# A change to a kernel

A Trainium2 kernel in raw Bass. Each change is traced through the code before it is run; then its result is given, and at the end why.

## The inputs

The reference program's inputs, by name, type and shape:

~~~text
L0_attn_x: float32 [2, 1024, 128]
L0_attn_Wq: float32 [128, 128]
L0_attn_bq: float32 [128]
L0_attn_Wk: float32 [128, 128]
L0_attn_bk: float32 [128]
L0_attn_Wv: float32 [128, 128]
L0_attn_bv: float32 [128]
L0_attn_Wa: float32 [16, 128]
L0_attn_ba: float32 [16]
L0_attn_Wb: float32 [16, 128]
L0_attn_bb: float32 [16]
L0_attn_conv_q: float32 [128, 1, 4]
L0_attn_conv_k: float32 [128, 1, 4]
L0_attn_conv_v: float32 [128, 1, 4]
L0_attn_Wo: float32 [128, 128]
L0_attn_bo: float32 [128]
L0_ffn_w_gate: float32 [352, 128]
L0_ffn_w_up: float32 [352, 128]
L0_ffn_w_down: float32 [128, 352]
L1_attn_Wqkv: float32 [128, 384]
L1_attn_bqkv: float32 [384]
L1_attn_Wproj: float32 [128, 128]
L1_attn_bproj: float32 [128]
L1_ffn_gate_w: float32 [128, 8]
L1_ffn_sh_gate: float32 [128, 256]
L1_ffn_sh_up: float32 [128, 256]
L1_ffn_sh_down: float32 [256, 128]
L1_ffn_rt_gate: float32 [8, 128, 256]
L1_ffn_rt_up: float32 [8, 128, 256]
L1_ffn_rt_down: float32 [8, 256, 128]
~~~

## The kernel

This version passes the check below. Parts that the changes do not touch are left out, as marked.

~~~python
import concourse.bass as bass
from concourse import mybir
from contextlib import ExitStack
F32 = mybir.dt.float32
BF16 = mybir.dt.bfloat16
I32 = mybir.dt.int32
ALU = mybir.AluOpType
ACT = mybir.ActivationFunctionType
AX = mybir.AxisListType
BATCH, SEQ, D = 2, 1024, 128
TOKENS = BATCH * SEQ
P = 128
TILES = TOKENS // P
BANK = 512
# ... lines 15 to 22 left out
SLOTS = TILES + EXPERTS - 1
def wait(eng, sem, value):
    if not isinstance(value, int) or value > 0:
        eng.wait_ge(sem, value)
class Chain:
    def __init__(self, eng, sem):
        self.eng, self.sem, self.n = eng, sem, 0
    def mark(self, instruction):
        instruction.then_inc(self.sem, 1)
        self.n += 1
        return self.n
    def link(self, instruction):
        self.mark(instruction)
        self.eng.wait_ge(self.sem, self.n)
class Kernel:
    def __init__(self, nc, ctx):
        self.nc, self.ctx, self.stage = nc, ctx, 0
        self.x = self.sb("residual", [P, TILES, D])
        self.stats = self.sb("ln_stats", [P, TILES, 6])
        self.eps = self.sb("ln_eps", [P, 1])
        self.ident = self.sb("ident", [P, P])
        self.stage_sems = None
        self.s_ident = self.sem("s_ident")
# ... lines 46 to 52 left out
    def sb(self, name, shape, dt=F32, ctx=None):
        return (ctx or self.ctx).enter_context(self.nc.sbuf_tensor(name, shape, dt))
    def ps(self, name, shape, dt=F32, ctx=None):
        return (ctx or self.ctx).enter_context(self.nc.psum_tensor(name, shape, dt))
    def sem(self, name):
        if self.stage_sems is None:
            return self.ctx.enter_context(self.nc.semaphore(name))
        self.stage_sems.append(self.nc.alloc_semaphore(name=name))
        return self.stage_sems[-1]
    def in_stage(self, stage, *args):
        self.stage_sems = []
        stage(self, *args)
        self.nc.clear_and_free_semaphores(self.stage_sems)
        self.nc.all_engine_barrier()
        self.stage_sems = None
LN_STEPS = 7
def keep_busy(k, bank, count):
    for _ in range(count):
        k.nc.tensor.matmul(bank, k.ident[:, :], k.ident[:, :].unsqueeze(1).to_broadcast([P, BANK // P, P]), start=True, stop=True)
class Norm:
    def __init__(self, k, tag, ctx, xn=None):
        self.k, self.nc = k, k.nc
        self.stats = k.stats
        self.tmp = k.sb(f"ln_tmp{tag}", [P, 5, TILES], ctx=ctx)
        self.mean = k.sb(f"mean{tag}", [P, TILES], ctx=ctx)
        self.rstd = k.sb(f"rstd{tag}", [P, TILES], ctx=ctx)
        self.std = k.sb(f"std{tag}", [P, TILES], ctx=ctx)
        self.xn = xn if xn is not None else k.sb(f"xn{tag}", [P, TILES, D], ctx=ctx)
        self.s_var = k.sem(f"s_var{tag}")
        self.s_std = k.sem(f"s_std{tag}")
        self.s_rstd = k.sem(f"s_rstd{tag}")
        self.s_xn = k.sem(f"s_xn{tag}")
    def on_vector_stats(self, ch):
# ... lines 86 to 91 left out
        nc.vector.scalar_tensor_tensor(tmp[:, 4, :], tmp[:, 3, :], D / 4, tmp[:, 2, :], ALU.mult, ALU.add).then_inc(self.s_var, 1)
    def on_scalar(self, act):
        act.preload_act_table(ACT.Sqrt)
        act.wait_ge(self.s_var, 1)
        self.nc.scalar.activation(self.std[:, :], self.tmp[:, 4, :], ACT.Sqrt, bias=self.k.eps[:, 0:1], scale=1.0 / D).then_inc(self.s_std, 1)
# ... lines 97 to 99 left out
    def on_vector_apply(self, dve, at=0, count=TILES):
        dve.wait_ge(self.s_rstd, 1)
        for t in range(at, at + count):
            self.nc.vector.tensor_scalar(self.xn[:, t, :], self.k.x[:, t, :], self.mean[:, t:t + 1],
                                         self.rstd[:, t:t + 1], ALU.subtract, ALU.mult).then_inc(self.s_xn, 1)
class Quant:
    LINKS = 6
    SCALED = 4
    def __init__(self, k, tag, width, ctx, spare=None):
        self.nc, self.w, self.nb = k.nc, width, width // QBLOCK
        small = spare if spare is not None else k.sb(f"q_small{tag}", [P, 2 * self.nb], ctx=ctx)[:, :]
        self.amax, self.inv = small[:, 0:self.nb], small[:, self.nb:2 * self.nb]
        self.scale = k.sb(f"q_scale{tag}", [P, 2, self.nb], ctx=ctx)
        self.xs = k.sb(f"q_xs{tag}", [P, width], ctx=ctx)
        self.magic = k.sb(f"q_magic{tag}", [P, 2, width], ctx=ctx)
        self.y = k.sb(f"q_y{tag}", [P, 2, width], ctx=ctx)
# ... lines 116 to 119 left out
    def on_vector(self, ch, src, slot, s_y):
# ... lines 121 to 127 left out
        nc.vector.scalar_tensor_tensor(self.y[:, slot, :], xs, ONE_BELOW, magic, ALU.mult, ALU.add).then_inc(s_y, 1)
    def on_gpsimd_round(self, slot, at=slice(None)):
# ... lines 130 to 137 left out
class Prepare:
    WIDTH = 6 * D + FF
    def __init__(self, k, a, delta, gu, ctx):
        self.k, self.nc, self.a, self.delta = k, k.nc, a, delta
        self.raw = k.sb("w_raw", [P, self.WIDTH], ctx=ctx)
        self.quantised = k.sb("w_quantised", [P, self.WIDTH], ctx=ctx)
        self.q = Quant(k, "w", self.WIDTH, ctx)
        self.turned = [gu[:, 0, 0], gu[:, 0, 1], gu[:, 1, 0]]
        (self.s_x, self.s_w, self.s_dve, self.s_y, self.s_round, self.s_wq, self.s_tp, self.s_ready) = (
            k.sem(n) for n in ("s_x", "s_w", "s_wdve", "s_wy", "s_wround", "s_wq", "s_wtp", "s_wready"))
    def on_sync(self, sp):
        raw, a = self.raw, self.a
        sp.dma_start(raw[:, 6 * D:], a["w_down"]).then_inc(self.s_w, 16)
        for m, w in enumerate((a["w_gate"], a["w_up"])):
            sp.dma_start(raw[:, (3 * m) * D:(3 * m + 2) * D].rearrange("p (t c) -> p t c", t=2),
                         w[0:2 * P, :].rearrange("(t p) c -> p t c", p=P)).then_inc(self.s_w, 16)
            sp.dma_start(raw[0:FF - 2 * P, (3 * m + 2) * D:(3 * m + 3) * D], w[2 * P:FF, :]).then_inc(self.s_w, 16)
        sp.dma_start(self.k.x[:, :, :], a["x"].rearrange("b (t p) c -> p (b t) c", p=P)).then_inc(self.s_x, 16)
        self.delta.on_sync(sp, a)
        sp.wait_ge(self.delta.s_w, 16 * self.delta.LOADS)
# ... lines 158 to 168 left out
    def on_vector(self, dve):
# ... lines 170 to 174 left out
        dve.wait_ge(self.s_w, 5 * 16)
# ... lines 176 to 186 left out
        ins.then_inc(self.s_tp, 1)
    def on_scalar(self, act):
        nc, k = self.nc, self.k
        act.wait_ge(self.s_tp, 1)
        for m in range(2):
            nc.scalar.copy(k.gu_wT[:, m * FF:(m + 1) * FF], self.turned[m][:, 0:FF])
# ... lines 193 to 199 stand in the diff
    XG = 4
    XTILES = TILES // XG
    XAFTER = {1: 3}
    with ExitStack() as ctx:
        W2 = 2 * FF
        ln = Norm(k, tag, ctx)
# ... lines 206 to 217 left out
        names = ("s_ldve", "s_xdve", "s_xy", "s_xround", "s_xq", "s_xtp", "s_xqT", "s_gu", "s_silu", "s_h", "s_hdve", "s_hy",
                 "s_hround", "s_hq", "s_htp", "s_hqT", "s_yd", "s_res")
        (s_ldve, s_xdve, s_xy, s_xround, s_xq, s_xtp, s_xqT, s_gu, s_silu, s_h, s_hdve, s_hy, s_hround, s_hq, s_tp, s_hqT,
         s_yd, s_res) = (k.sem(f"{n}{tag}") for n in names)
        with nc.Block() as block:
            if prepare:
                @block.sync
                def _(sp):
                    prepare.on_sync(sp)
            if moe:
# ... lines 228 to 233 stand in the diff
                def quantise_x(g):
                    wait(dve, ln.s_xn, (g + 1) * XTILES)
                    wait(dve, s_xq, g - 1)
                    qx.on_vector(chx, ln.xn[:, g * XTILES:(g + 1) * XTILES, :].rearrange("p t c -> p (t c)"), g % 2, s_xy)
                def quantise_h(j):
                    dve.wait_ge(s_silu, j + 1)
                    nc.vector.tensor_tensor(h[:, :, :], silu[:, :, :], gu[:, :, 1, 0:FF], ALU.mult).then_inc(s_h, 1)
                    dve.wait_ge(s_h, j + 1)
                    wait(dve, s_hq, j - 1)
# ... lines 243 to 245 left out
                own = Chain(dve, s_ldve)
# ... lines 247 to 266 left out
            def _(pool):
                def finish_x(g):
# ... lines 269 to 271 left out
                    wait(pool, s_xtp, g - 1)
                    qx.on_gpsimd_scale(xq[:, g % 2, :], g % 2).then_inc(s_xq, 1)
                def finish_h(j):
# ... lines 275 to 277 left out
                    wait(pool, s_tp, j)
# ... lines 279 to 297 left out
            def _(pe):
                def turn_x(g, evicted):
                    pe.wait_ge(s_xq, g + 1)
                    wait(pe, s_hqT, evicted)
                    wait(pe, s_xqT, g - 1)
# ... lines 303 to 305 left out
                def gate_up(j):
                    pe.wait_ge(s_xqT, j // 2 + 1)
                    wait(pe, s_h, j)
# ... lines 309 to 315 left out
                def turn_h(j):
                    pe.wait_ge(s_hq, j + 1)
                    pe.wait_ge(s_xqT, XG if j > 1 else XG - 1)
                    wait(pe, s_hqT, j)
# ... lines 320 to 323 left out
                def residual(j):
                    wait(pe, s_res, j - 1)
# ... lines 326 to 336 left out
                def turn_last(s):
                    pe.wait_ge(s_hq, PAIRS + s)
                    wait(pe, s_hqT, LAST)
# ... lines 340 to 379 left out
            def _(act):
                def columns(g):
                    act.wait_ge(s_xtp, g + 1)
                    nc.scalar.copy(xqT[:, g * XTILES * P:(g + 1) * XTILES * P], tp[:, g % 2, :]).then_inc(s_xqT, 1)
                def gate(j):
                    act.wait_ge(s_gu, j + 1)
                    wait(act, s_h, j)
                    nc.scalar.activation(silu[:, :, :], gu[:, :, 0, 0:FF], ACT.Silu).then_inc(s_silu, 1)
                def residual(j):
                    act.wait_ge(s_yd, j + 1)
                    nc.scalar.copy(k.x[:, 2 * j:2 * j + 2, :].rearrange("p t c -> p (t c)"), y[:, j % 2, 0:2 * D]).then_inc(s_res, 1)
                def hidden_columns(j):
                    act.wait_ge(s_tp, j + 1)
                    wait(act, s_yd, j)
                    nc.scalar.copy(hqT[:, :, 0:2, :].rearrange("p s t c -> p s (t c)"), tp[:, :, 0:2 * P])
                    nc.scalar.copy(hqT[0:KT[2][1], :, 2, :], tp[0:KT[2][1], :, 2 * P:3 * P]).then_inc(s_hqT, 1)
# ... lines 396 to 415 left out
                for s in range(2):
                    act.wait_ge(s_tp, PAIRS + s)
                    nc.scalar.copy(hqT[:, s, 0:2, :].rearrange("p s c -> p (s c)"), tp[:, s, 0:2 * P])
                    nc.scalar.copy(hqT[0:KT[2][1], s, 2, :], tp[0:KT[2][1], s, 2 * P:3 * P]).then_inc(s_hqT, 1)
                    act.wait_ge(s_yd, PAIRS + s)
                    nc.scalar.copy(k.x[:, 2 * LAST + s, :], y[:, 1 - s, 0:D]).then_inc(s_res, 1)
HEADS = 16
DH = D // HEADS
# ... lines 424 to 426 left out
NC = BATCH * CHUNKS
PAIRS = CHUNK // 2
NORM_EPS = 1e-6
class Delta:
    def __init__(self, k, ctx):
        self.k, self.nc = k, k.nc
        self.same_head = k.sb("same_head", [P, P], ctx=ctx)
        self.channel = k.sb("channel", [P, DH], ctx=ctx)
        self.ones = k.sb("ones", [P, 1], ctx=ctx)
        self.pick = k.sb("pick", [P, DH, P], ctx=ctx)
        self.place = k.sb("place", [P, DH, P], ctx=ctx)
        self.wT = k.sb("d_wT", [P, 3, P], ctx=ctx)
        self.gT = k.sb("d_gT", [P, 2, HEADS], ctx=ctx)
        self.bias = k.sb("d_bias", [P, 5], ctx=ctx)
        self.taps = k.sb("d_taps", [P, 3, TAPS], ctx=ctx)
        self.woT = k.sb("d_woT", [P, P], ctx=ctx)
        self.bo = k.sb("d_bo", [P, P], ctx=ctx)
        self.q_norm = k.sb("d_q_norm", [P, 2, TILES], ctx=ctx)
        self.q_scale = k.sb("d_q_scale", [P, TILES], ctx=ctx)
        self.s_mask, self.s_maskv, self.s_w = k.sem("s_mask"), k.sem("s_maskv"), k.sem("s_dw")
        self.LOADS = 15
    def on_sync(self, sp, w):
        for m, name in enumerate("qkv"):
            sp.dma_start(self.wT[:, m, :], w[f"w{name}T"]).then_inc(self.s_w, 16)
            sp.dma_start(self.bias[:, m:m + 1], w[f"b{name}"]).then_inc(self.s_w, 16)
            sp.dma_start(self.taps[:, m, :], w[f"conv_{name}"]).then_inc(self.s_w, 16)
        for m, name in enumerate("ab"):
            sp.dma_start(self.gT[:, m, :], w[f"w{name}T"]).then_inc(self.s_w, 16)
            sp.dma_start(self.bias[:, 3 + m:4 + m], w[f"b{name}"]).then_inc(self.s_w, 16)
        sp.dma_start(self.woT[:, :], w["woT"]).then_inc(self.s_w, 16)
        sp.dma_start(self.bo[:, :], w["bo"].to_broadcast([P, P])).then_inc(self.s_w, 16)
    def on_gpsimd(self, pool):
# ... lines 459 to 464 left out
        nc.gpsimd.affine_select(out=heads(self.same_head), in_=heads(self.same_head), compare_op=ALU.is_ge, fill=0.0, base=0,
                                pattern=[[-DH, HEADS], [0, DH]], channel_multiplier=1).then_inc(self.s_mask, 1)
        pool.wait_ge(self.s_mask, 3)
        nc.gpsimd.affine_select(out=heads(self.same_head), in_=heads(self.same_head), compare_op=ALU.is_ge, fill=0.0,
                                base=DH - 1, pattern=[[DH, HEADS], [0, DH]], channel_multiplier=-1).then_inc(self.s_mask, 1)
# ... lines 470 to 482 left out
def delta_attention(k, delta):
    with ExitStack() as ctx:
# ... lines 485 to 497 left out
        with ExitStack() as inner:
# ... lines 499 to 503 left out
            first = k.sb("first", [P, PAIRS, DH, NC], ctx=inner)
# ... lines 505 to 510 left out
def delta_front(k, delta, kT, decay, nab, bv, qpad, qdiag, xnT):
# ... lines 512 to 521 left out
    with ExitStack() as ctx:
# ... lines 523 to 535 left out
        ps = k.ps("proj", [P, 4, BANK], ctx=ctx)
# ... lines 537 to 542 left out
        with nc.Block() as block:
# ... lines 544 to 619 left out
            def _(act):
# ... lines 621 to 623 left out
                def projected(n):
# ... lines 625 to 627 left out
                    nc.scalar.activation(pad[m][:, b, LEAD + o:LEAD + o + BANK], ps[:, n % 4, :], ACT.Silu,
                                         bias=delta.bias[:, m:m + 1]).then_inc(s_used, 1)
# ... lines 630 to 727 left out
def delta_scan(k, delta, hist, qT, kT, decay, nab, bv, s1, qpad, qdiag, xnT):
# ... lines 729 to 735 left out
    with ExitStack() as ctx:
# ... lines 737 to 754 left out
        s_prod, s_sum, s_u, s_y, s_w, s_o1, s_o2, s_dec, s_added, s_state, s_kept = (
# ... lines 756 to 767 left out
        with nc.Block() as block:
# ... lines 769 to 898 left out
            def _(dve):
# ... lines 900 to 905 left out
                def weights(kind, p):
# ... lines 907 to 956 left out
def delta_starts(k, delta, hist, first, qT, qa, decay, s1, qw, z, zT, za, zw, spare):
    nc = k.nc
    LAST = PAIRS - 1
    RING = 4
# ... lines 961 to 968 left out
        S = k.sb("S", [P, 2, BATCH, P], ctx=ctx)
# ... lines 970 to 1071 left out
    at = slice(c * BANK // CHUNK, (c + 1) * BANK // CHUNK)
    return (zT[:, :, at].rearrange("p t n -> p n t"), z[:, c * BANK:(c + 1) * BANK].rearrange("p (n t) -> p n t", t=CHUNK))
def z_scaled(pool, k, zT, za, zw, decay, w1, c):
    at = slice(c * BANK // CHUNK, (c + 1) * BANK // CHUNK)
    first = lambda ap: ap[:, :, :].rearrange("p (q t) n -> p q t n", t=2)[:, :, 0, at]
    return (k.nc.gpsimd.tensor_tensor(za[:, :, at], first(zT), first(decay), ALU.mult),
            k.nc.gpsimd.tensor_tensor(zw[:, :, at], first(zT), w1[:, 1, :, at], ALU.mult))
EARLY_Z = (0, 2)
LATE_Z = (1, 3)
def delta_out(k, delta, hist, first, z, kT, decay, w1, qw, zT, za, zw, oT, spare):
# ... lines 1082 to 1086 left out
    ORDER = EARLY_Z + LATE_Z
# ... lines 1088 to 1091 left out
        through = k.sb("through", [P, 2, LAST, DH, PERB], ctx=ctx)
# ... lines 1093 to 1193 left out
class Moe:
    def __init__(self, k, ctx):
        self.router = k.sb("m_router", [P, EXPERTS], ctx=ctx)
        self.shared_gu = k.sb("m_shared_gu", [P, 2, INNER], ctx=ctx)
        self.shared_down = k.sb("m_shared_down", [P, HALVES, D], ctx=ctx)
        self.gu = k.sb("m_gu", [P, EXPERTS, 2 * INNER], ctx=ctx)
        self.down = k.sb("m_down", [P, EXPERTS, HALVES * D], ctx=ctx)
        self.not_yet = k.sb("m_not_yet", [P, P], ctx=ctx)
        self.going = k.sb("m_going", [P, EXPERTS, TILES], ctx=ctx)
        self.ones = k.sb("m_ones", [P, P], ctx=ctx)
        self.falling = k.sb("m_falling", [P, EXPERTS], ctx=ctx)
        self.full = k.sb("m_full", [P, TILES], ctx=ctx)
        self.slot = k.sb("m_slot", [P, SLOTS], ctx=ctx)
        self.edge = k.sb("m_edge", [P, SLOTS], ctx=ctx)
        self.lane = k.sb("m_lane", [P, P], ctx=ctx)
        self.spare = k.sb("m_spare", [P, SLOTS], ctx=ctx)
        self.next = k.sb("m_next", [P, 1], ctx=ctx)
        self.s_w, self.s_c = k.sem("s_mw"), k.sem("s_mc")
        self.LOADS = 7
    def on_sync(self, k, sp, w):
        sp.dma_start(self.router[:, :], w["gate_w"]).then_inc(self.s_w, 16)
        sp.dma_start(self.shared_gu[:, 0, :], w["sh_gate"]).then_inc(self.s_w, 16)
        sp.dma_start(self.shared_gu[:, 1, :], w["sh_up"]).then_inc(self.s_w, 16)
        sp.dma_start(self.shared_down[:, :, :], w["sh_down"].rearrange("(t p) c -> p t c", p=P)).then_inc(self.s_w, 16)
        for m, name in enumerate(("rt_gate", "rt_up")):
            sp.dma_start(self.gu[:, :, m * INNER:(m + 1) * INNER], w[name].rearrange("e p i -> p e i")).then_inc(self.s_w, 16)
        sp.dma_start(self.down[:, :, :].rearrange("p e (t c) -> p e t c", c=D),
                     w["rt_down"].rearrange("e (t p) c -> p e t c", p=P)).then_inc(self.s_w, 16)
# ... lines 1222 to 1236 left out
def moe_ffn(k, moe, rows_dram, result_dram, tag, out=None):
# ... lines 1238 to 1241 left out
    with ExitStack() as ctx:
# ... lines 1243 to 1247 left out
        top, score, first, spot = (f(n, [P, TILES]) for n in ("top", "score", "first", "spot"))
# ... lines 1249 to 1260 left out
        rows, results = f("rows", [P, SLOTS, D]), f("results", [P, SLOTS, D])
        rowsT, silu, h, hT = f("rowsT", [P, 2, P]), f("r_silu", [P, 2, INNER]), f("r_h", [P, 2, INNER]), f("r_hT", [P, 2, INNER])
        back = f("back", [P, TILES, D])
        bank = k.ps(f"m_bank{tag}", [P, 8, BANK], ctx=ctx)
# ... lines 1265 to 1273 left out
        s_added, s_tx, s_xT, s_gu, s_silu, s_h, s_th, s_hT, s_y, s_res, s_stored, s_out = (k.sem(f"{n}{tag}") for n in names)
# ... lines 1275 to 1280 left out
        wide = lambda t, shape: t.unsqueeze(2).to_broadcast(shape)
        with nc.Block() as block:
# ... lines 1283 to 1313 left out
            def _(pe):
# ... lines 1315 to 1356 left out
                def to_columns(j):
                    pe.wait_ge(s_rows[j], 16)
                    if j >= 2:
                        pe.wait_ge(s_xT, j - 1)
                    else:
                        pe.wait_ge(s_filled, 1)
                    nc.tensor.transpose(tpx[:, j % 2, 0:P], rows[:, j, :], k.ident[:, :]).then_inc(s_tx, 1)
                def gate_up(j):
                    pe.wait_ge(s_xT, j + 1)
# ... lines 1366 to 1393 left out
                pe.wait_ge(moe.s_w, moe.LOADS * 16)
# ... lines 1395 to 1428 left out
            def _(act):
                def columns(j):
# ... lines 1431 to 1433 left out
                    nc.scalar.copy(rowsT[:, j % 2, :], tpx[:, j % 2, 0:P]).then_inc(s_xT, 1)
                def hidden_columns(j):
# ... lines 1436 to 1438 left out
                    nc.scalar.copy(hT[:, j % 2, :], tph[:, j % 2, 0:INNER]).then_inc(s_hT, 1)
# ... lines 1440 to 1446 left out
                for g in range(NB):
                    act.wait_ge(s_tp, g + 1)
                    nc.scalar.copy(xnT[:, g * BANK:(g + 1) * BANK], shared_gu[:, g // 2, g % 2, :]).then_inc(s_xnT, 1)
# ... lines 1450 to 1455 left out
                for t in range(TILES):
                    nc.scalar.activation(xs[:, t, :], ln.xn[:, t, :], ACT.Identity, scale=score[:, t:t + 1]).then_inc(s_xs, 1)
                act.wait_ge(s_slot, 1)
                nc.scalar.activation(number[:, :, 0, :], in_slot[:, :, :], ACT.Identity, scale=moe.next[:, 0:1]).then_inc(s_number, 1)
# ... lines 1460 to 1473 left out
            def _(dve):
# ... lines 1475 to 1481 left out
                def shared_residual(c):
                    dve.wait_ge(s_sy, c + 1)
                    xr = k.x[:, GROUP * c:GROUP * (c + 1), :].rearrange("p t c -> p (t c)")
                    nc.vector.scalar_tensor_tensor(xr, shared_y[:, c % 2, :], 0.5, xr, ALU.mult, ALU.add).then_inc(s_sres, 1)
# ... lines 1486 to 1508 left out
                def slot_and_lane():
# ... lines 1510 to 1513 left out
                    nc.vector.tensor_tensor(in_slot[:, :, :], wide(high[:, :], [P, TILES, SLOTS]),
                                            moe.edge[:, :].unsqueeze(1).to_broadcast([P, TILES, SLOTS]), ALU.is_equal).then_inc(s_slot, 1)
                    for g in range(NB):
                        at = slice(GROUP * g, GROUP * (g + 1))
                        nc.vector.tensor_tensor(in_lane[:, at, :], wide(low[:, at], [P, GROUP, P]),
                                                moe.lane[:, :].unsqueeze(1).to_broadcast([P, GROUP, P]), ALU.is_equal).then_inc(s_lane, 1)
                def sources():
                    dve.wait_ge(s_found, 1)
                    nc.vector.tensor_reduce(filled[:, :], numbers.rearrange("p (a s) -> p s a", a=2), AX.X, ALU.add).then_inc(s_filled, 1)
                    dve.wait_ge(s_filled, 1)
                    nc.vector.tensor_scalar(source[:, :], filled[:, :], -1.0, 0.0, ALU.add, ALU.max).then_inc(s_source, 1)
                def targets():
                    ch.link(nc.vector.scalar_tensor_tensor(vacant[:, :], filled[:, :], 0.0, moe.spare[:, :], ALU.is_equal, ALU.mult))
                    nc.vector.scalar_tensor_tensor(target[:, :], filled[:, :], -1.0, vacant[:, :], ALU.add, ALU.add).then_inc(s_target, 1)
# ... lines 1528 to 1562 left out
                for g in range(4):
                    dve.wait_ge(s_back[g], 16)
                    xr = k.x[:, 4 * g:4 * g + 4, :].rearrange("p t c -> p (t c)")
                    nc.vector.scalar_tensor_tensor(xr, back[:, 4 * g:4 * g + 4, :].rearrange("p t c -> p (t c)"), 0.5, xr,
                                                   ALU.mult, ALU.add).then_inc(s_added, 1)
                    if out is None:
                        dve.wait_ge(s_added, g + 1)
                        k.tile_stats(4 * g, 4)
QT = SEQ // P
PARTS = 3
# ... lines 1573 to 1578 stand in the diff
SCALE = float(DH) ** -0.5
MASKED = -1e30
BIG = 3e38
HALFQ = QT // 2
PLACE = [i if i < HALFQ else QT + HALFQ - 1 - i for i in range(QT)]
def queries_of(j, par):
# ... lines 1585 to 1601 left out
EARLY = 3
def pieces_of(u):
    at, out = 0, []
# ... lines 1605 to 1621 left out
def maxima_due(u):
    return min(HEADS * NMX, AHEAD + u + 1)
ENDED = min(u for u in range(HEADS * NST) if maxima_due(u) == HEADS * NMX)
def rows_due(u):
    return HEADS if u >= ENDED + SETTLE else max(0, (maxima_due(u) - SETTLE) // NMX)
def values_due(u):
    if u >= HEADS * NST - 1:
        return HEADS * len(VALUES)
# ... lines 1630 to 1633 left out
def ring_table():
    order, m = [], 0
    for u in range(-1, HEADS * NST):
        if u >= 0:
            order.append((0, u))
        while m < maxima_due(u):
            order.append((1, m))
# ... lines 1641 to 1647 stand in the diff
    RING = 4
    ring = ring_table()
    with ExitStack() as ctx:
# ... lines 1651 to 1660 stand in the diff
        future = k.sb("c_future", [P, 2, P], BF16, ctx=ctx)
# ... lines 1662 to 1668 stand in the diff
        negmax = k.sb("negmax", [P, BATCH, QT], ctx=ctx)
        left = k.sb("nm_left", [P, BATCH, QT], ctx=ctx)
        nparts = k.sb("nparts", [P, 2, BATCH, PARTS, QT], BF16, ctx=ctx)
        ones = k.sb("c_ones", [PARTS, SEQ], BF16, ctx=ctx)
# ... lines 1673 to 1678 stand in the diff
        rec = k.sb("c_rec", [P, 2 * P], ctx=ctx)
# ... lines 1680 to 1689 stand in the diff
            k.sem(n) for n in ("s_mx", "s_nm", "s_neg", "s_split", "s_ms", "s_tm", "s_tme", "s_row", "s_st", "s_pt",
                               "s_mk", "s_av", "s_ot", "s_den", "s_crec", "s_bc", "s_yn", "s_cy"))
        s_yt = [k.sem("s_yt0"), k.sem("s_yt1")]
        s_sum = k.sem("s_csum")
        NOUT = 8
        def slot_of(x):
            return bank[:, 2 * ring[x][0]:2 * ring[x][0] + 2, :]
        def free_slot(eng, x):
            before = ring[x][1]
# ... lines 1699 to 1706 stand in the diff
                o, at = HALFP * b, slice(b * SEQ, (b + 1) * SEQ)
                for first, end in GATHERED[m]:
                    eng.dma_start((QA, KA)[m][o:o + (end - first) * DH, h0:h1, :],
                                  parts_dram[m, first:end].rearrange("s (d h) t -> (s d) h t", h=HEADS)[:, h0:h1, at]).then_inc(s_gat[g], 16)
                    o += (end - first) * DH
        def output_of(eng, h, g):
            par, b = divmod(g, BATCH)
            dst = YT[h * DH:(h + 1) * DH, b, :].rearrange("p (n two c) -> p two n c", two=2, c=P)[:, par]
            eng.dma_start(dst, OT[32 * g:32 * g + DH, h % 2, :].rearrange("p (n c) -> p n c", c=P)).then_inc(s_yt[h % 2], 16)
            eng.dma_start(den[h * DH + 2 * g:h * DH + 2 * g + 2, :], OT[32 * g + DH:32 * g + DH + 1, h % 2, :]).then_inc(s_yt[h % 2], 16)
# ... lines 1717 to 1742 stand in the diff
                    for b in range(BATCH):
                        o = HALFP * b + MAXROW
                        sp.dma_start(QA[o:o + PARTS, h, :], nrows[b * PARTS * QT:(b + 1) * PARTS * QT, :]).then_inc(s_row, 16)
                def send_out(h, groups):
                    sp.wait_ge(s_ot, h + 1)
                    for g in groups:
                        if h < HEADS - 1 or g % BATCH == 0:
                            output_of(sp, h, g)
                rows = outs = ended = 0
                for u in range(-1, HEADS * NST + 1):
                    while rows < rows_due(u):
                        send_rows(rows)
# ... lines 1755 to 1757 left out
                        if EARLY + rows < len(GROUPS):
                            gather(sp, EARLY + rows, 0)
                            gather(sp, EARLY + rows, 1)
# ... lines 1761 to 1768 left out
            def _(pool):
                nc.gpsimd.memset(ones[:, :], 1.0).then_inc(s_ones, 1)
                nc.gpsimd.memset(zeros[:, :], 0.0).then_inc(s_set, 1)
                nc.gpsimd.memset(zb[:, :], 0.0).then_inc(s_set, 1)
                nc.gpsimd.memset(fresh[:, :, :], -BIG).then_inc(s_fresh, 1)
                pool.wait_ge(s_fresh, 1)
                for p in range(HALFQ):
                    first = (2 * HALFQ + 1) * p
                    nc.gpsimd.memset(fresh[:, :, first], BIG).then_inc(s_fresh, 1)
                    nc.gpsimd.memset(fresh[:, :, first + p + 1], BIG).then_inc(s_fresh, 1)
                nc.gpsimd.memset(V[:, :, :, :, DH:DH + 1].rearrange("p b j h a -> p (b j h a)"), 1.0).then_inc(s_set, 1)
                nc.gpsimd.tensor_copy(sel[:, :, :, :], k.ident[:, :].rearrange("p (h s) -> p s h", s=DH).unsqueeze(3).to_broadcast(
                    [P, DH, HEADS, DH])).then_inc(s_set, 1)
                pool.wait_ge(s_set, 4)
                for n, base in enumerate((0, HALFP, -HALFP)):
                    nc.gpsimd.affine_select(out=shifted[:, n, :], in_=zb[:, :], compare_op=ALU.not_equal, fill=1.0, base=base,
                                            pattern=[[-1, P]], channel_multiplier=1).then_inc(s_set, 1)
                    nc.gpsimd.affine_select(out=shifted[:, 3 + n, :], in_=zb[:, :], compare_op=ALU.is_ge, fill=MASKED, base=base,
                                            pattern=[[-1, P]], channel_multiplier=1).then_inc(s_set, 1)
                pool.wait_ge(s_set, 10)
                for n, t in enumerate((idm, future)):
# ... lines 1790 to 1795 stand in the diff
                    nc.gpsimd.tensor_tensor(k.x[:, :, :], k.x[:, :, :], wide[:, 1, :].unsqueeze(1).to_broadcast([P, TILES, D]),
                                            ALU.add).then_inc(s_bias, 1)
                def split(h):
                    pool.wait_ge(s_neg, h + 1)
                    wait(pool, s_tm, h - 1)
                    nm, lf, q = negmax[:, :, :], left[:, :, :], nparts[:, h % 2]
# ... lines 1802 to 1806 left out
                    nc.gpsimd.tensor_tensor(q[:, :, 0, :], nm, z, ALU.add).then_inc(s_split, 1)
                    pool.wait_ge(s_split, 4 * h + 2)
                    nc.gpsimd.tensor_tensor(lf, nm, q[:, :, 0, :], ALU.subtract).then_inc(s_split, 1)
                    pool.wait_ge(s_split, 4 * h + 3)
                    nc.gpsimd.tensor_tensor(q[:, :, 1, :], lf, z, ALU.add).then_inc(s_split, 1)
                    pool.wait_ge(s_split, 4 * h + 4)
                    nc.gpsimd.tensor_tensor(q[:, :, 2, :], lf, q[:, :, 1, :], ALU.subtract).then_inc(s_ms, 1)
                def causal(u):
                    _, pieces = pieces_of(u)
                    starts = [pieces[m][3] + P * (PLACE[pieces[m][0]] // 2 - pieces[m][2]) for m in MASKS[u % NST]]
                    if starts:
                        pool.wait_ge(s_pt, u + 1)
                        for n, at in enumerate(starts):
                            diag = PT[:, u % PRING, :, at:at + P]
# ... lines 1821 to 1823 left out
                rows = 0
                for u in range(-1, HEADS * NST):
                    while rows < (HEADS if u >= ENDED else maxima_due(u) // NMX):
                        split(rows)
                        if rows == 0:
                            add_bias()
                        rows += 1
                    if u >= 0:
                        causal(u)
            @block.vector
            def _(dve):
                ln.on_vector_stats(Chain(dve, s_ldve))
                ln.on_vector_rstd(dve)
                ln.on_vector_apply(dve)
# ... lines 1838 to 1844 stand in the diff
                    dve.wait_ge(s_hi, n + 1)
# ... lines 1846 to 1852 stand in the diff
                dve.wait_ge(s_set, 3)
                for g in range(4):
                    dve.wait_ge(s_v, g + 1)
                    b, j0 = g * 4 // QT, g * 4 % QT
                    nc.vector.tensor_tensor(V[:, b, j0:j0 + 4, :, 0:DH], bank[:, g, :].rearrange("p (j h d) -> p j h d", j=4, d=DH),
                                            wide[:, 0, :].rearrange("p (h d) -> p h d", d=DH).unsqueeze(1).to_broadcast([P, 4, HEADS, DH]),
                                            ALU.add).then_inc(s_vcopy, 1)
                dve.wait_ge(s_fresh, 1 + 2 * HALFQ)
                for m in range(HEADS * NMX):
                    h, n = m // NMX, m % NMX
                    if n == 0:
                        wait(dve, s_neg, h - 1)
# ... lines 1865 to 1867 left out
                    if n == NMX - 1:
                        dve.wait_ge(s_nm, m + 1)
                        wait(dve, s_ms, h - 1)
                        nc.vector.tensor_tensor_scan(runmax[:, h % 2].rearrange("p b n -> p (b n)"), fresh[:, :, :].rearrange("p b n -> p (b n)"),
                                                     blockmax[:, h % 2].rearrange("p b n -> p (b n)"), 0.0, ALU.max, ALU.min).then_inc(s_neg, 1)
                for r in range(2):
                    dve.wait_ge(s_yt[r], 16 * NOUT * HEADS // 2)
                nc.vector.reciprocal(rec[:, :], den[:, :]).then_inc(s_rec, 1)
                for b in range(BATCH):
                    for par in range(2):
# ... lines 1878 to 1880 left out
                        nc.vector.tensor_tensor(y, y, bank[:, g, :].rearrange("p (n c) -> p n c", c=P), ALU.mult).then_inc(s_yn, 1)
                for g in range(4):
                    dve.wait_ge(s_y, g + 1)
                    for t in range(4 * g, 4 * g + 4):
                        ins = nc.vector.bn_stats(k.stats[:, t, :], bank[:, 4 + g, (t % 4) * D:(t % 4 + 1) * D])
                    ins.then_inc(s_sum, 1)
            @block.scalar
            def _(act):
# ... lines 1889 to 1897 stand in the diff
                for n in range(NQK):
                    m, r = n % 2, n % RING
# ... lines 1900 to 1913 stand in the diff
                    wait(act, s_row, 16 * BATCH * h)
                    nc.scalar.copy(nrows[:, :], tm[0:BATCH * PARTS * QT, 0:P]).then_inc(s_tme, 1)
                def copy_out(h):
                    act.wait_ge(s_av, (h + 1) * len(VALUES))
                    wait(act, s_yt[h % 2], 16 * NOUT * (h // 2))
                    nc.scalar.copy(OT[:, h % 2, :], O).then_inc(s_ot, 1)
                rows = outs = 0
                for u in range(-1, HEADS * NST + 1):
                    if 0 <= u < HEADS * NST:
# ... lines 1923 to 1925 left out
                        nc.scalar.activation(PT[:, u % PRING, :, :], slot_of((0, u)), ACT.Exp, scale=SCALE).then_inc(s_pt, 1)
                    while rows < rows_due(u):
                        rows_out(rows)
                        rows += 1
# ... lines 1930 to 1932 left out
                act.wait_ge(s_ot, HEADS)
                for g in range(1, 2 * BATCH, BATCH):
                    output_of(act, HEADS - 1, g)
                for g in range(4):
                    act.wait_ge(s_sum, g + 1)
                    nc.scalar.copy(k.x[:, 4 * g:4 * g + 4, :].rearrange("p t c -> p (t c)"), bank[:, 4 + g, :])
            @block.tensor
            def _(pe):
                def turn_tiles(c):
                    for t in range(4 * c, 4 * c + 4):
                        pe.wait_ge(ln.s_xn, t + 1)
                        o = PLACE[t % QT] % HALFQ * P
                        ins = nc.tensor.transpose(bank[:, c, o:o + P], ln.xn[:, t, :], k.ident[:, :])
                    ins.then_inc(s_t, 1)
                def project(c):
                    pe.wait_ge(s_xT, c + 1)
                    for m in range(2):
                        n = 2 * c + m
# ... lines 1951 to 1957 stand in the diff
                    if c + 1 < NB:
                        turn_tiles(c + 1)
                    project(c)
                for t in range(TILES):
                    o = (t // QT * QT + PLACE[t % QT]) * P
                    ins = nc.tensor.matmul(bank[:, t // 4, (t % 4) * D:(t % 4 + 1) * D], xnT[:, o:o + P], wqkv[:, 2 * D:],
                                           start=True, stop=True)
                    if t % 4 == 3:
                        ins.then_inc(s_v, 1)
                pe.wait_ge(s_vcopy, 4)
                pe.wait_ge(s_rest, NQK)
                pe.wait_ge(s_set, 18)
                def group_of(h):
                    return next(g for g, (h0, h1) in enumerate(GROUPS) if h0 <= h < h1)
# ... lines 1972 to 1978 stand in the diff
                    for n, end in zip(starts, starts[1:] + [HALFQ]):
                        i, spot = blocks[n]
                        for b in range(BATCH):
                            at = slice(HALFP * b, HALFP * b + MAXROW)
                            ins = nc.tensor.matmul(out[:, b, n * P:end * P], QA[at, h, PLACE[i] * P:(PLACE[i] + 1) * P],
                                                   KA[at, h, spot * P:(spot + end - n) * P], start=True, stop=True, skip_group_check=True)
                    for n, (i, spot) in enumerate(blocks):
                        if spot == PLACE[i]:
                            for s in range(2):
                                for b in range(BATCH):
                                    at = slice(HALFP * b, HALFP * (b + 1))
# ... lines 1990 to 1992 left out
                def max_to_rows(h):
                    pe.wait_ge(s_ms, h + 1)
                    wait(pe, s_tme, h)
                    nc.tensor.transpose(tm[0:BATCH * PARTS * QT, 0:P], nparts[:, h % 2].rearrange("p b s i -> p (b s i)"),
                                        shifted[:, 0, :]).then_inc(s_tm, 1)
                def score_item(u):
                    h, pieces = pieces_of(u)
                    if u % NST == 0:
                        pe.wait_ge(s_row, 16 * BATCH * (h + 1))
                        if h == 0:
                            pe.wait_ge(s_fill, 16 * BATCH)
# ... lines 2004 to 2011 left out
                def value_group(a):
# ... lines 2013 to 2016 left out
                    if a % len(VALUES) == 0:
                        wait(pe, s_ot, h)
# ... lines 2019 to 2041 left out
                pe.wait_ge(s_ot, HEADS)
                pe.wait_ge(s_bias, 1)
# ... lines 2044 to 2055 left out
                for t in range(TILES):
# ... lines 2057 to 2059 left out
                    ins = nc.tensor.matmul(bank[:, 4 + t // 4, (t % 4) * D:(t % 4 + 1) * D], YT[:, t // QT, o:o + P],
                                           wp[:, :], start=False, stop=True, skip_group_check=True)
                    if t % 4 == 3:
                        ins.then_inc(s_y, 1)
def build_program(nc, a, out):
    with ExitStack() as ctx:
        k = Kernel(nc, ctx)
        rows_dram = nc.dram_tensor("scaled_rows", (TOKENS, D), F32, kind="Internal").ap()
        result_dram = nc.dram_tensor("routed_results", (TOKENS + SLOTS * P, D), F32, kind="Internal").ap()
        parts_dram = nc.dram_tensor("qk_parts_dram", (2, 4, D, TOKENS), BF16, kind="Internal").ap()
        k.ffn_weights(ctx)
        with ExitStack() as early:
            delta = Delta(k, early)
# ... lines 2073 to 2081 stand in the diff
    import concourse.bacc as bacc
    from concourse.bass_utils import run_bass_kernel_spmd
    d0 = {n[len("L0_attn_"):]: np.asarray(v) for n, v in inputs.items() if n.startswith("L0_attn_")}
    arrays = {"x": d0["x"], "woT": d0["Wo"].T, "bo": d0["bo"].reshape(1, D)}
    for n in "qkv":
        arrays[f"w{n}T"] = d0[f"W{n}"].T
# ... lines 2088 to 2094 left out
    for n in ("Wproj", "bproj"):
        arrays[n.lower()] = inputs[f"L1_attn_{n}"]
    for n in ("Wqkv", "bqkv"):
# ... lines 2098 to 2110 left out
~~~

## The check

Each version is built for the chip and then run in the instruction-level simulator with its race detector on. The run must end, and the outputs must be finite and agree with the reference within bounds. A version can fail by a data race, a semaphore race, a deadlock, NaN or inf, wrong values, a read of memory that it has not written, or a refusal by the build. The simulator fills memory that was never written with NaN and refuses most reads of bytes that still belong to an earlier tile. The race detector takes semaphore waits and drains, with what follows from them, as order. Queue order serves between TensorE's matmuls and transposes, except in the row-tile case below; on another engine it does not order a compute instruction's write after an earlier compute instruction's read, whatever the distance. It also counts as data races, when nothing orders them, two engines on one PSUM bank and 32-partition quadrant, reads included; two matmuls from different row tiles of one tiling mode into one bank and quadrant; and two Pool instructions in which different Q7 cores both read or both write the same 16 partitions, the cores being counted from each operand's start partition. A wait on an engine's compute instruction covers its earlier compute instructions. Most reads of SBUF or PSUM bytes last written under another tensor's name are refused, padding included.

## Change 1, to the kernel above

~~~diff
--- before.py
+++ after.py
@@ -193,7 +193,7 @@
         nc.scalar.activation(k.down_wT[:, 0:2, :].rearrange("p t c -> p (t c)"), self.turned[2][:, 0:2 * D], ACT.Identity, scale=0.5)
         nc.scalar.activation(k.down_wT[0:KT[2][1], 2, :], self.turned[2][0:KT[2][1], 2 * D:3 * D], ACT.Identity, scale=0.5
                              ).then_inc(self.s_ready, 1)
-def fp4_ffn(k, tag, a, moe=None, delta=None):
+def fp4_ffn(k, tag, a, moe=None, delta=None, causal=None):
     nc = k.nc
     PAIRS = TILES // 2
     LAST = PAIRS - 1
@@ -228,6 +228,7 @@
                 @block.sync
                 def _(sp):
                     moe.on_sync(k, sp, a)
+                    causal.on_sync(sp, a)
             @block.vector
             def _(dve):
                 chx, chh = Chain(dve, s_xdve), Chain(dve, s_hdve)
@@ -1573,6 +1574,8 @@
 SLOT = ((1, 0, 2), (0, 2, 1))
 STORED = (((0, 2), (1, 3)), ((0, 3), (0, 1)))
 GATHERED = (((0, 2), (0, 4)), ((2, 4), (0, 4)))
+ROWS = [[slot for first, end in ranges for slot in range(first, end)] for ranges in STORED]
+ORDER = [[rows[n] for first, end in ranges for n in range(first, end)] for rows, ranges in zip(ROWS, GATHERED)]
 PRODUCTS = 6
 MAXROW = PRODUCTS * DH
 HALFP = P // BATCH
@@ -1641,7 +1644,22 @@
             m += 1
     place = {x: n for n, x in enumerate(order)}
     return {x: (n % SLOTS_ST, order[n - SLOTS_ST] if n >= SLOTS_ST else None) for x, n in place.items()}
-def causal_attention(k, w, parts_dram, tag="_c"):
+class CausalWeights:
+    LOADS = 6
+    def __init__(self, k, ctx):
+        self.qkv = k.sb("c_wqkv", [P, 3 * D], ctx=ctx)
+        self.proj = k.sb("c_wp", [P, D], ctx=ctx)
+        self.bias = k.sb("c_bias", [P, 2], ctx=ctx)
+        self.wide = k.sb("c_wide", [P, 2, D], ctx=ctx)
+        self.s_w = k.sem("s_cw")
+    def on_sync(self, sp, w):
+        sp.dma_start(self.qkv[:, :], w["wqkv"]).then_inc(self.s_w, 16)
+        for m in range(2):
+            sp.dma_start(self.bias[:, m:m + 1], w["bqkv"][m * D:(m + 1) * D].rearrange("(p a) -> p a", a=1)).then_inc(self.s_w, 16)
+        sp.dma_start(self.wide[:, 0, :], w["bqkv"][2 * D:].rearrange("(a n) -> a n", a=1).to_broadcast([P, D])).then_inc(self.s_w, 16)
+        sp.dma_start(self.wide[:, 1, :], w["bproj"].rearrange("(a n) -> a n", a=1).to_broadcast([P, D])).then_inc(self.s_w, 16)
+        sp.dma_start(self.proj[:, :], w["wproj"]).then_inc(self.s_w, 16)
+def causal_attention(k, weights, parts_dram, tag="_c"):
     nc = k.nc
     NB = TOKENS // BANK
     NQK = 2 * NB
@@ -1651,10 +1669,7 @@
         QA = k.sb("QA", [P, HEADS, SEQ], BF16, ctx=ctx)
         KA = k.sb("KA", [P, HEADS, SEQ], BF16, ctx=ctx)
         V = k.sb("V", [P, BATCH, QT, HEADS, DH + 1], ctx=ctx)
-        wqkv = k.sb("c_wqkv", [P, 3 * D], ctx=ctx)
-        wp = k.sb("c_wp", [P, D], ctx=ctx)
-        bias = k.sb("c_bias", [P, 2], ctx=ctx)
-        wide = k.sb("c_wide", [P, 2, D], ctx=ctx)
+        wqkv, wp, bias, wide = weights.qkv, weights.proj, weights.bias, weights.wide
         zb = k.sb("c_zb", [P, P], BF16, ctx=ctx)
         shifted = k.sb("c_shifted", [P, 6, P], BF16, ctx=ctx)
         idm = k.sb("c_idm", [P, 2, P], BF16, ctx=ctx)
@@ -1662,7 +1677,6 @@
         sel = k.sb("c_sel", [P, DH, HEADS, DH], ctx=ctx)
         xnT = k.sb("xnT_c", [P, TOKENS], ctx=ctx)
         rest = k.sb("qk_rest", [P, RING, BANK], ctx=ctx)
-        parts = k.sb("qk_parts", [P, RING, PARTS, BANK], BF16, ctx=ctx)
         blockmax = k.sb("blockmax", [P, 2, BATCH, len(BLOCKS)], ctx=ctx)
         runmax = k.sb("runmax", [P, 2, BATCH, len(BLOCKS)], ctx=ctx)
         fresh = k.sb("c_fresh", [P, BATCH, len(BLOCKS)], ctx=ctx)
@@ -1673,6 +1687,7 @@
         nrows = k.sb("nrows", [BATCH * PARTS * QT, P], BF16, ctx=ctx)
         zeros = k.sb("zeros16", [P, BATCH * QT], ctx=ctx)
         PT = k.sb("PT", [P, PRING, BATCH, BANK], ctx=ctx)
+        parts = PT[:, :, :, :].rearrange("p r b c -> p (r b c)").bitcast(BF16).rearrange("p (n s c) -> p n s c", s=PARTS, c=BANK)
         OT = k.sb("OT", [P, 2, BANK], ctx=ctx)
         YT = k.sb("YT", [P, BATCH, SEQ], ctx=ctx)
         den = k.sb("c_den", [P, 2 * P], ctx=ctx)
@@ -1680,10 +1695,11 @@
         bank = k.ps("c_bank", [P, 8, BANK], ctx=ctx)
         ln = Norm(k, tag, ctx)
         O, tm = bank[:, 6, :], bank[:, 7, :].bitcast(BF16)
-        (s_w, s_ldve, s_t, s_xT, s_qk, s_hi, s_rest, s_mid, s_lo, s_v, s_vcopy, s_set, s_fill, s_bias, s_ones, s_fresh) = (
-            k.sem(n) for n in ("s_cw", "s_cldve", "s_ct", "s_cxT", "s_qk", "s_hi", "s_rest", "s_mid", "s_lo", "s_v",
+        s_w = weights.s_w
+        (s_ldve, s_t, s_xT, s_qk, s_hi, s_rest, s_mid, s_lo, s_v, s_vcopy, s_set, s_fill, s_bias, s_ones, s_fresh) = (
+            k.sem(n) for n in ("s_cldve", "s_ct", "s_cxT", "s_qk", "s_hi", "s_rest", "s_mid", "s_lo", "s_v",
                                "s_vcopy", "s_cset", "s_cfill", "s_cbias", "s_cones", "s_cfresh"))
-        s_out = [k.sem(f"s_parts{r}") for r in range(RING)]
+        s_out = k.sem("s_parts")
         s_gat = [k.sem(f"s_gather{g}") for g in range(len(GROUPS))]
         (s_mx, s_nm, s_neg, s_split, s_ms, s_tm, s_tme, s_row, s_st, s_pt, s_mk, s_av, s_ot, s_den, s_rec, s_bc, s_yn,
          s_y) = (
@@ -1699,8 +1715,14 @@
             if before is not None:
                 eng.wait_ge((s_pt, s_nm)[before[0]], before[1] + 1)
         def all_stored(eng):
-            for r in range(RING):
-                eng.wait_ge(s_out[r], 16 * len(STORED[r % 2]) * NQK // RING)
+            eng.wait_ge(s_out, 16 * len(STORED[0]) * NQK)
+        def first_head(eng, m, b):
+            eng.wait_ge(s_lo, 4 * b + m + 3)
+            o = HALFP * b
+            for slot in ORDER[m]:
+                eng.dma_start((QA, KA)[m][o:o + DH, 0, :].rearrange("d (c t) -> d c t", t=BANK),
+                              parts[0:P:HEADS, 4 * b + m:4 * b + m + 3:2, slot, :]).then_inc(s_gat[0], 16)
+                o += DH
         def gather(eng, g, m):
             h0, h1 = GROUPS[g]
             for b in range(BATCH):
@@ -1717,26 +1739,24 @@
         with nc.Block() as block:
             @block.sync
             def _(sp):
-                sp.dma_start(wqkv[:, :], w["wqkv"]).then_inc(s_w, 16)
-                for m in range(2):
-                    sp.dma_start(bias[:, m:m + 1], w["bqkv"][m * D:(m + 1) * D].rearrange("(p a) -> p a", a=1)).then_inc(s_w, 16)
-                sp.dma_start(wide[:, 0, :], w["bqkv"][2 * D:].rearrange("(a n) -> a n", a=1).to_broadcast([P, D])).then_inc(s_w, 16)
-                sp.dma_start(wide[:, 1, :], w["bproj"].rearrange("(a n) -> a n", a=1).to_broadcast([P, D])).then_inc(s_w, 16)
-                sp.dma_start(wp[:, :], w["wproj"]).then_inc(s_w, 16)
                 sp.wait_ge(s_ones, 1)
                 for b in range(BATCH):
                     o = HALFP * b + MAXROW
                     sp.dma_start(KA[o:o + PARTS, :, :], ones[:, :].unsqueeze(1).to_broadcast([PARTS, HEADS, SEQ])).then_inc(s_fill, 16)
                 for n in range(NQK):
                     c, m = n // 2, n % 2
+                    if n == 4:
+                        first_head(sp, 1, 0)
+                    if n == 7:
+                        first_head(sp, 1, 1)
                     sp.wait_ge(s_lo, n + 1)
                     to = 0
                     for first, end in STORED[m]:
                         sp.dma_start(parts_dram[m, to:to + end - first, :, c * BANK:(c + 1) * BANK].rearrange("s p t -> p s t"),
-                                     parts[:, n % RING, first:end, :]).then_inc(s_out[n % RING], 16)
+                                     parts[:, n, first:end, :]).then_inc(s_out, 16)
                         to += end - first
                 all_stored(sp)
-                for g in range(EARLY):
+                for g in range(1, EARLY):
                     gather(sp, g, 1)
                 def send_rows(h):
                     sp.wait_ge(s_tme, h + 1)
@@ -1790,6 +1810,10 @@
                     for half, s, shift in ((0, 0, 0), (0, 1, 1), (1, 0, 2), (1, 1, 0)):
                         at = slice(HALFP * half, HALFP * (half + 1))
                         nc.gpsimd.tensor_copy(t[at, s, :], shifted[at, 3 * n + shift, :]).then_inc(s_set, 1)
+                pool.wait_ge(s_set, 18)
+                for n in range(NQK):
+                    pool.wait_ge(s_rest, n + 1)
+                    nc.gpsimd.tensor_copy(parts[:, n, SLOT[n % 2][1], :], rest[:, n % RING, :]).then_inc(s_mid, 1)
                 def add_bias():
                     pool.wait_ge(s_w, 6 * 16)
                     pool.wait_ge(ln.s_xn, TILES)
@@ -1838,7 +1862,7 @@
                 def low(n):
                     dve.wait_ge(s_mid, n + 1)
                     hi, mid, lo = SLOT[n % 2]
-                    nc.vector.tensor_tensor(parts[:, n % RING, lo, :], rest[:, n % RING, :], parts[:, n % RING, mid, :],
+                    nc.vector.tensor_tensor(parts[:, n, lo, :], rest[:, n % RING, :], parts[:, n, mid, :],
                                             ALU.subtract).then_inc(s_lo, 1)
                 for n in range(NQK):
                     m = n % 2
@@ -1846,7 +1870,7 @@
                     if n >= RING:
                         dve.wait_ge(s_lo, n - RING + 1)
                     nc.vector.scalar_tensor_tensor(rest[:, n % RING, :], bank[:, 4 + n % RING, :], bias[:, m:m + 1],
-                                                   parts[:, n % RING, SLOT[m][0], :], ALU.add, ALU.subtract).then_inc(s_rest, 1)
+                                                   parts[:, n, SLOT[m][0], :], ALU.add, ALU.subtract).then_inc(s_rest, 1)
                     if n >= 1:
                         low(n - 1)
                 low(NQK - 1)
@@ -1889,9 +1913,6 @@
                 def columns(c):
                     act.wait_ge(s_t, c + 1)
                     nc.scalar.copy(xnT[:, c * BANK:(c + 1) * BANK], bank[:, c, :]).then_inc(s_xT, 1)
-                def middle(n):
-                    act.wait_ge(s_rest, n + 1)
-                    nc.scalar.copy(parts[:, n % RING, SLOT[n % 2][1], :], rest[:, n % RING, :]).then_inc(s_mid, 1)
                 ln.on_scalar(act)
                 act.wait_ge(s_w, 6 * 16)
                 columns(0)
@@ -1900,14 +1921,12 @@
                     if m == 0 and n // 2 + 1 < NB:
                         columns(n // 2 + 1)
                     act.wait_ge(s_qk, n + 1)
-                    wait(act, s_out[r], 16 * len(STORED[m]) * (n // RING))
-                    nc.scalar.activation(parts[:, r, SLOT[m][0], :], bank[:, 4 + r, :], ACT.Identity, bias=bias[:, m:m + 1]).then_inc(s_hi, 1)
-                    if n >= 1:
-                        middle(n - 1)
-                middle(NQK - 1)
+                    nc.scalar.activation(parts[:, n, SLOT[m][0], :], bank[:, 4 + r, :], ACT.Identity, bias=bias[:, m:m + 1]).then_inc(s_hi, 1)
                 act.preload_act_table(ACT.Exp)
+                for b in range(BATCH):
+                    first_head(act, 0, b)
                 all_stored(act)
-                for g in range(EARLY):
+                for g in range(1, EARLY):
                     gather(act, g, 0)
                 def rows_out(h):
                     act.wait_ge(s_tm, h + 1)
@@ -1951,7 +1970,7 @@
                         wait(pe, s_rest, n - RING + 1)
                         nc.tensor.matmul(bank[:, 4 + n % RING, :], wqkv[:, m * D:(m + 1) * D], xnT[:, c * BANK:(c + 1) * BANK],
                                          start=True, stop=True).then_inc(s_qk, 1)
-                keep_busy(k, bank[:, 7, :], 4)
+                keep_busy(k, bank[:, 7, :], 2)
                 pe.wait_ge(s_w, 6 * 16)
                 turn_tiles(0)
                 for c in range(NB):
@@ -1972,7 +1991,7 @@
                 def max_item(m):
                     h, blocks = m // NMX, BLOCKS[HALFQ * (m % NMX):HALFQ * (m % NMX + 1)]
                     if m % NMX == 0:
-                        pe.wait_ge(s_gat[group_of(h)], 16 * 2 * 2 * BATCH)
+                        pe.wait_ge(s_gat[group_of(h)], 16 * 2 * BATCH * (PRODUCTS if h == 0 else 2))
                     free_slot(pe, (1, m))
                     out = slot_of((1, m))
                     starts = [n for n in range(HALFQ) if n == 0 or blocks[n] != (blocks[n - 1][0], blocks[n - 1][1] + 1)]
@@ -2073,9 +2092,10 @@
             k.in_stage(fp4_ffn, "_f1", a, None, delta)
             k.in_stage(delta_attention, delta)
         moe = Moe(k, ctx)
-        k.in_stage(fp4_ffn, "_f2", a, moe)
+        causal = CausalWeights(k, ctx)
+        k.in_stage(fp4_ffn, "_f2", a, moe, None, causal)
         k.in_stage(moe_ffn, moe, rows_dram, result_dram, "_m1")
-        k.in_stage(causal_attention, a, parts_dram)
+        k.in_stage(causal_attention, causal, parts_dram)
         k.in_stage(moe_ffn, moe, rows_dram, result_dram, "_m2", out)
 def kernel(**inputs):
     import numpy as np
~~~

### Trace

1. The hunks, in order.
- `fp4_ffn` gains `causal=None`. Its `if moe:` sync block also runs `causal.on_sync(sp, a)`.
- New globals `ROWS` and `ORDER`.
- New `CausalWeights`: four SBUF tensors and `s_cw`, loaded by six DMAs. `causal_attention` takes it, and the old tensors become aliases.
- `parts` is now a bf16 view of `PT`, indexed by n instead of `n % RING`.
- `s_out` becomes one semaphore. `first_head` copies head 0 from `parts` into `QA`/`KA` on `s_gat[0]`.
- SP drops its weight loads, calls `first_head` at n = 4 and n = 7, and gathers from group 1.
- Pool takes the middle part, after a wait on `s_set` 18. DVE indices change. ACT loses `middle` and its `s_out` wait.
- `keep_busy` goes from 4 to 2. The head-0 gather wait becomes 16·2·BATCH·PRODUCTS. `build_program` passes the new object.

2. Weight lifetime. `causal = CausalWeights(k, ctx)` runs outside `in_stage`, so `stage_sems is None` and `s_cw` comes from the outer context. `clear_and_free_semaphores` at the ends of f2 and m1 does not touch it. The first call passes `a, None, delta`, so `moe` is falsy and `causal.on_sync` is skipped. The second passes `a, moe, None, causal`. Six DMAs raise `s_cw` to 96.

3. Who waits for those weights? PE and ACT have `wait_ge(s_w, 6 * 16)`, and Pool has it in `add_bias`. DVE reads `bias` after `dve.wait_ge(s_hi, n + 1)`, raised by an ACT instruction behind ACT's wait. DVE reads `wide[:, 0]` after `s_v`, which is behind PE's wait. Every reader is ordered after the full count, which the Trainium skill requires of a DMA semaphore.

4. Could the f2 loads overwrite bytes still in use from the freed `early` tensors? The delta stage ended with `all_engine_barrier()`. The `moe` tensors, allocated at the same point, are loaded by the same block.

5. Space. The new outer tensors take (384 + 128 + 2 + 256)·4 = 3080 B per partition through f2, m1 and m2. The causal stage loses 4·3·512·2 = 12288 B. The totals for f2 and moe cannot be formed from the printed lines; the growth is small.

6. Shape of the view. `PT` has PRING·2·512 fp32, which is PRING·2048 bf16. One n takes 3·512 = 1536. Eight n need 12288, so PRING = 6 fits exactly; 3 would give only four and 8 would not divide. PRING's line is left out. The view keeps the tensor's name, so the rule on bytes written under another name is met.

7. `ORDER`. `ROWS[0]` is [0,1,1,2] and `ROWS[1]` is [0,1,2,0]. `GATHERED[0]` picks indices 0,1,0,1,2,3, giving slots [0,1,0,1,1,2]. `GATHERED[1]` picks 2,3,0,1,2,3, giving [2,0,0,1,2,0]. Each has six entries, so 6·8 = 48 rows = MAXROW, in the order that `gather` lays down with its `(s d)`. `delta_out` has its own local `ORDER`, so the global does not disturb it.

8. `first_head` addresses. In DRAM the row is `(d h)`, so head 0 is rows 0, 16, …, 112, which is `parts[0:P:HEADS]`: eight partitions. n = 4b+m and 4b+m+2 are chunks 2b and 2b+1 of batch b. Source [8, 2, 512] matches destination `d c t` [8, 2, 512]. The partition step sits in dim 0, where the Trainium skill says a DMA takes its partition; later dims stay inside the row.

9. Is the source complete? The wait is `s_lo` ≥ 4b+m+3: ACT 3 and 7, SP 4 and 8. low(2) gives s_lo = 3, and n = 2 is the last chunk for m=0, b=0. For m=1, b=1 the last n is 7 and s_lo = 8. `low(n)` waits `s_mid`, Pool waits `s_rest`, and the DVE residual waits `s_hi`, so all three slots are written before the DMA.

10. Counts. `s_gat[0]`: 2 m · 2 b · 6 DMAs · 16 = 384, and the wait is 16·2·2·6 = 384. `s_out`: 8 n · 2 · 16 = 256, and the wait is 16·2·8 = 256. Both are waited only at their totals, so no partial count is relied on. Group 0 must be head 0 alone for `h == 0` to fit; the GROUPS line is left out.

11. Pool loop. For the new copies: `rest[:, n % RING]` is fp32 SBUF and the output is bf16 SBUF, with no PSUM operand. The preceding copies use partitions 64–127, where core numbering starts at the operand; `pool.wait_ge(s_set, 18)` orders them. The sum is 4 + 6 + 8 = 18, so the wait can be met. Later Pool work on all 128 partitions keeps the same core mapping.

12. Deadlock? Pool's setup waits only on its own semaphores in the lines shown. At n = 4 DVE waits `s_lo` ≥ 1, from low(0), which needs s_mid = 1, which needs s_rest = 1. low(0) is issued at n = 1, before n = 4. At the end, `low(7)` needs Pool n = 7, which needs s_rest 8, already issued. SP's first_head at n = 7 waits for 8, as its own store does. Nothing that `low(7)` needs waits back on SP's work in this block.

13. Removed waits. ACT's `s_out` wait guarded ring reuse of `parts`; each n now has its own place. ACT's `s_rest` wait in `middle` goes too: `hi(n)` for n = 4 reads bank 4 after `s_qk` 5, and PE issued that after `wait(pe, s_rest, 1)`. `rest[0]` is rewritten at n = 4 after s_lo ≥ 1, which follows Pool's read through `s_mid`. Banks 4–7 see ACT, then DVE, ordered by `s_hi`.

14. Can Exp overwrite `PT` while `parts` is still read? The stores are covered by `all_stored(act)`, 256. The head-0 reads on the SP and ACT queues finish before `s_gat[0]` = 384, which PE waits on in `max_item(0)`. PE's score for u = 0 also waits `s_row`, which depends on the maxima of head 0. ACT's wait before Exp falls in a left-out line, but its input is PE's score, and the `s_st` chain follows the gather. DVE's reads end before s_lo = 8, which the stores waited on.

15. `keep_busy` writes bank 7 only, with PE in front of PE. Fewer repeats remove no write that anyone reads.

16. Weighing. The riskiest access is Exp writing `PT` over `parts`; `eng.wait_ge(s_out, 16 * len(STORED[0]) * NQK)` and the 384 wait on `s_gat[0]` close it. What remains is unseen: PRING, GROUPS and the space in f2 and moe. No fault follows from the printed lines, so a pass is expected.

Verdict before the run: it passes the check (chance of passing: 79 in 100).

### Result

The version passed the check. It also gave the right result on a Trainium2 chip.

## Why change 1 passed

A near version failed with a data race:

~~~text
RaceCondition: Serialization hazard (Pool instruction with Q7 core 0 reading SBUF partitions 64-79 then Pool instruction with Q7 core 4 reading SBUF partitions 64-79): the earlier instruction is Pool instruction #276 and engine Pool is only synchronized with Pool instructions through #268 when the current instruction issues; two Q7 cores both reading, or both writing, the same 16 SBUF partitions at the same time can corrupt data and hang the Pool engine (seen on trn2 hardware). Make the Pool engine wait for the earlier instruction's completion before it issues the current one.
Earlier instruction:
[cut]
~~~

From that version to this one:

~~~diff
--- before.py
+++ after.py
@@ -1811,4 +1811,5 @@
                         at = slice(HALFP * half, HALFP * (half + 1))
                         nc.gpsimd.tensor_copy(t[at, s, :], shifted[at, 3 * n + shift, :]).then_inc(s_set, 1)
+                pool.wait_ge(s_set, 18)
                 for n in range(NQK):
                     pool.wait_ge(s_rest, n + 1)
~~~

The change puts eight Pool copies into `parts` directly behind the setup copies. A setup copy with `half` = 1 starts at partition 64, so its core 0 reads partitions 64–79 of `shifted`. The new copy of `rest[:, n % RING, :]` starts at 0 on all 128 partitions, so its core 4 reads partitions 64–79. The message forbids two cores reading the same 16 partitions with no wait between. The GPSIMD skill page agrees that consecutive Pool instructions are not a barrier between cores.

`pool.wait_ge(s_set, 18)` closes it: the increments are 4 + 6 + 8 = 18, so the wait covers the last setup copy. The near version lacks only that line. Its message has Pool synchronised through #268, with #276 still open. #269 to #276 are eight instructions, likely the eight setup copies after `pool.wait_ge(s_set, 10)`. `pool.wait_ge(s_rest, n + 1)` does not help, because the printed DVE chain behind it does not follow those copies.

In the starting kernel the next printed Pool work was `split`, behind `pool.wait_ge(s_neg, h + 1)`. That is reached through PE, which had passed `pe.wait_ge(s_set, 18)` (part of the chain is in left-out lines).

The other large risk, Exp writing `PT` over `parts`, is held by the totals 256 on `s_out` and 384 on `s_gat[0]`.

The trace in hindsight. The forecast was right. Step 11 decided it: it named the core numbering and closed it with `pool.wait_ge(s_set, 18)`, which the near version shows is necessary. One phrase in step 11 is false: "The preceding copies use partitions 64–127". Four of the eight use 0–63 and four use 64–127; the last two use 64–127, so the conclusion holds.

The other counts recompute: 3080 B, 12288 B, 48 rows, 384, 256, and `s_lo` waits 3, 7, 4 and 8. Step 16 ranked `PT` as the riskiest access, while the near version broke at Pool.

Steps 5, 6, 10 and 14 rested on left-out lines. The pass settles that the build finds space and that PRING and GROUPS fit.

To carry over. When Pool work over all 128 partitions is added behind Pool copies that start at another partition, count the cores from each operand's start and look for a Pool wait that covers the last earlier copy; a wait on another engine's semaphore serves only if its chain follows that copy.
